# A change to a kernel

A Trainium2 kernel in raw Bass. Each change is traced through the code before it is run; then its result is given, and at the end why.

## The inputs

The reference program's inputs, by name, type and shape:

~~~text
x: float32 [2, 2048, 512]
cond_512: float32 [2, 256]
itok_BxS_0_999: int32 [2, 2048]
itok_BxS_0_4: int32 [2, 2048]
cond_64: float32 [2, 64]
fside_Bx32_0: float32 [2, 32]
mask_BxS_ik0: int32 [2, 2048]
L0_cond_weight: float32 [512, 512]
L0_cond_bias: float32 [512]
L0_cond_affine_w: float32 [512, 256]
L0_cond_affine_b: float32 [512]
L0_attn_alpha: float32 [1, 1, 512]
L0_attn_fc_w: float32 [512, 512]
L0_attn_fc_b: float32 [512]
L0_attn_fc_r_w: float32 [512, 512]
L0_attn_fc_r_b: float32 [512]
L0_attn_fc_i_w: float32 [512, 512]
L0_attn_fc_i_b: float32 [512]
L0_attn_fc_gate_w: float32 [512, 512]
L0_attn_fc_gate_b: float32 [512]
L0_attn_norm_w: float32 [512]
L0_attn_norm2_w: float32 [512]
L0_attn_mlp_gate_w: float32 [1536, 512]
L0_attn_mlp_gate_b: float32 [1536]
L0_attn_mlp_fc_w: float32 [1536, 512]
L0_attn_mlp_fc_b: float32 [1536]
L0_attn_out_w: float32 [512, 1536]
L0_attn_out_b: float32 [512]
L0_cond2_pw_g: float32 [500, 512]
L0_cond2_pw_b: float32 [500, 512]
L0_cond2_cp_g: float32 [5, 512]
L0_cond2_cp_b: float32 [5, 512]
L0_cond2_tm_g: float32 [5, 512]
L0_cond2_tm_b: float32 [5, 512]
L0_cond2_ms_g: float32 [3, 512]
L0_cond2_ms_b: float32 [3, 512]
L0_cond2_mem_W1: float32 [256, 512]
L0_cond2_mem_b1: float32 [512]
L0_cond2_mem_W2: float32 [512, 512]
L0_cond2_mem_b2: float32 [512]
L0_cond2_mem_g: float32 [512]
L0_cond2_mem_be: float32 [512]
L0_cond2_noi_W1: float32 [64, 512]
L0_cond2_noi_b1: float32 [512]
L0_cond2_noi_W2: float32 [512, 512]
L0_cond2_noi_b2: float32 [512]
L0_cond2_noi_g: float32 [512]
L0_cond2_noi_be: float32 [512]
L0_cond2_res_W1: float32 [32, 512]
L0_cond2_res_b1: float32 [512]
L0_cond2_res_W2: float32 [512, 512]
L0_cond2_res_b2: float32 [512]
L0_cond2_res_g: float32 [512]
L0_cond2_res_be: float32 [512]
L0_cond2_int_W1: float32 [3072, 512]
L0_cond2_int_b1: float32 [512]
L0_cond2_int_W2: float32 [512, 512]
L0_cond2_int_b2: float32 [512]
L0_cond2_int_g: float32 [512]
L0_cond2_int_be: float32 [512]
L0_cond2_aw: float32 [6]
L0_ffn_rhs: float32 [512, 512]
~~~

## The kernel

This version passes the check below. Parts that the changes do not touch are left out, as marked.

~~~python
import concourse.bass as bass
from concourse import mybir
from contextlib import ExitStack
F32 = mybir.dt.float32
F32R = mybir.dt.float32r
BF16 = mybir.dt.bfloat16
I32 = mybir.dt.int32
ALU = mybir.AluOpType
ACT = mybir.ActivationFunctionType
AX = mybir.AxisListType
RMAX = bass.bass_isa.ReduceOp.max
P = 128
D = 512
KT = D // P
BATCH, SEQ = 2, 2048
TOK = BATCH * SEQ
BT = 512
NB = TOK // BT
BPB = SEQ // BT
TT = BT // P
# ... lines 21 to 27 left out
MAGIC = 1.5 * 2.0 ** 23
# ... lines 29 to 39 left out
def adaln_attn_ffn_kernel(nc, ins, out):
# ... lines 41 to 46 left out
    with ctx:
        ps = [ctx.enter_context(nc.psum_tensor(f"bank{i}", [P, 512], F32)) for i in range(8)]
# ... lines 49 to 82 left out
def attention_half(nc, block, sems, ps, vec, v, ident, ins, xT, hs2_d):
    mem = ExitStack()
    with mem:
        def sb(name, shape, dt=F32):
            return mem.enter_context(nc.sbuf_tensor(name, shape, dt))
# ... lines 88 to 99 left out
        rstd = sb("rstd1", [P, BT])
# ... lines 101 to 146 left out
        C, HS, R, I = ps[0:2], ps[2:4], ps[4:6], ps[6:8]
# ... lines 148 to 279 left out
        def _(act):
            def x_parts(b, q):
# ... lines 282 to 284 left out
                for k in range(KT):
                    act.activation(xr[:, 0, k, :], xin[:, k, :], ACT.Copy,
                                   scale=cur[:, q, k:k + 1]).then_inc(x_high, 1)
            def y_tile(b, q, m):
# ... lines 289 to 291 left out
                act.activation(y[:, q, m, :], C[m % 2][:], ACT.Identity, scale=cur[:, q, KT + m:KT + m + 1],
                               bias=v("cond_bias", m)).then_inc(y_evac, 1)
# ... lines 294 to 309 left out
            def decay(b, q, m):
# ... lines 311 to 316 left out
                act.activation(ti[:, m % 2, :], I[m % 2][:], ACT.Tanh, scale=0.5,
                               bias=half_b[:, KT + m:KT + m + 1]).then_inc(i_evac, 1)
                act.wait_ge(r_evac, KT * b + m + 1)
                act.wait_ge(scanned, KT * b)
                act.activation(a[:, m, :], tr[:], ACT.Exp, scale=c4[:, m:m + 1],
                               bias=c4[:, m:m + 1]).then_inc(a_exp, 1)
            def body(b, q, nxt, nxt2):
# ... lines 324 to 341 left out
                for m in range(KT):
                    act.wait_ge(a_sq, KT * b + m + 1)
                    act.activation(a2[:, m, :], a2[:, m, :], ACT.Sqrt, scale=-0.25,
                                   bias=quarter).then_inc(q_done, 1)
# ... lines 346 to 358 left out
            def y_early(b, m):
                act.wait_ge(y_ps, KT * b + m + 1)
                act.activation(y[:, b, m, :], YB[b][m][:], ACT.Identity, scale=dem[:, m, 0:1],
                               bias=v("cond_bias", m)).then_inc(y_evac, 1)
# ... lines 363 to 414 left out
        def _(dve):
# ... lines 416 to 429 left out
            def clip(b, q, ms=range(KT)):
                for m in ms:
                    dve.wait_ge(y_evac, KT * b + m + 1)
                    dve.tensor_scalar(y[:, q, m, :], y[:, q, m, :], CLAMP, -CLAMP,
                                      ALU.min, ALU.max).then_inc(y_clip, 1)
# ... lines 435 to 440 left out
            def normalise(b, q):
# ... lines 442 to 446 left out
                for k in range(KT):
                    dve.wait_ge(h_high, KT * b + k + 1)
                    dve.tensor_tensor(hr[:, q, 1, k, :], hf[:, k, :], hr[:, q, 0, k, :].bitcast(F32),
                                      ALU.subtract).then_inc(h_low, 1)
            def tile(b, q, m):
                dve.wait_ge(i_evac, KT * b + m + 1)
                dve.tensor_scalar(ti[:, m % 2, :], ti[:, m % 2, :], 1.0, None, ALU.add).then_inc(i_one, 1)
# ... lines 454 to 457 left out
                dve.scalar_tensor_tensor(out=u[:, m, :], in0=HS[m % 2][:], scalar=v("fc_b", m),
                                         in1=ti[:, m % 2, :], op0=ALU.add, op1=ALU.mult).then_inc(u_done, 1)
                dve.wait_ge(a_exp, KT * b + m + 1)
                dve.tensor_scalar(a[:, m, :], a[:, m, :], 1.0, None, ALU.min).then_inc(a_min, 1)
            def body(b, q, nxt, nxt2):
# ... lines 463 to 482 left out
                for m in range(KT):
# ... lines 484 to 487 left out
                    dve.tensor_tensor_scan(so[:, m, :], a[:, m, :], u[:, m, :], carry[:, m, :],
                                           ALU.mult, ALU.add).then_inc(scanned, 1)
# ... lines 490 to 493 left out
            def split_low(n, ks=range(KT)):
                for k in ks:
# ... lines 496 to 498 left out
                    dve.scalar_tensor_tensor(out=parts[n][:, 1, k], in0=raw[:, n, k], scalar=w_scale(n, k),
                                             in1=parts[n][:, 0, k].bitcast(F32), op0=ALU.mult,
                                             op1=ALU.subtract).then_inc(w_low, 1)
            def prepare():
                done = [0]
                def link(i):
                    done[0] += 1
                    i.then_inc(s_dch, 1)
                    dve.wait_ge(s_dch, done[0])
# ... lines 508 to 522 left out
                for b in range(BATCH):
                    dve.scalar_tensor_tensor(out=sty[:, :, b], in0=pv[:, :, b], scalar=float(WD) ** -0.5,
                                             in1=v("affine_b"), op0=ALU.mult, op1=ALU.add).then_inc(s_sty, 1)
# ... lines 526 to 534 left out
                dve.tensor_scalar(small[:, 20:28], I[1][:, 0:8], 1e-8, None, ALU.add).then_inc(s_dem_in, 1)
# ... lines 536 to 554 left out
def mlp_half(nc, block, sems, handover, ps, v, ident, ins, x_nat, hs2_d, x1_d):
    mem = ExitStack()
    with mem:
        def sb(name, shape, dt=F32):
            return mem.enter_context(nc.sbuf_tensor(name, shape, dt))
# ... lines 560 to 574 left out
        rstd = sb("rstd2", [P, BT])
# ... lines 576 to 602 left out
        def _(sp):
            def load(b, q):
                sp.dma_start(z[:, q], hs2_d[:, :, bass.ts(b, BT)]).then_inc(z_loaded[q], 16)
# ... lines 606 to 614 left out
            def first():
# ... lines 616 to 618 left out
                for n, (src, raw, _, _, _) in enumerate(chunks):
                    sp.dma_start(raw, src).then_inc(w_loaded[n], 16)
                    if n == 0:
                        sp.wait_ge(handover["hs2"], KT * NB)
                        sp.dma_start(hs2_d[:, :, bass.ts(NB - 1, BT)], handover["last"][:]).then_inc(handover["stored"], 16)
# ... lines 624 to 629 left out
        def _(pe):
# ... lines 631 to 636 left out
            def product(b, bank, w, j, done):
# ... lines 638 to 646 left out
                i.then_inc(done, 1)
# ... lines 648 to 703 left out
        def _(act):
# ... lines 705 to 717 left out
            def root(b):
# ... lines 719 to 721 left out
                act.activation(rstd[:], FB[0][:], ACT.Sqrt, bias=eps6[:]).then_inc(rms, 1)
            def h_parts(b):
                if not (isinstance(b, int) and b == 0):
                    act.wait_ge(f_ps, FT * b)
                for k in range(KT):
                    act.wait_ge(h_full, KT * b + k + 1)
                    act.activation(hr[:, 0, k, :], hf[:, k, :], ACT.Copy).then_inc(h_high, 1)
            def body(b, q, prev, nxt):
                for j in range(FT):
# ... lines 731 to 733 left out
                    act.activation(gg[:], G[j % 2][:], ACT.Gelu, bias=v("mlp_gate_b", j)).then_inc(g_evac, 1)
# ... lines 735 to 737 left out
                    act.activation(pr[:, j % 2, 0, :], pf[:], ACT.Copy).then_inc(p_high, 1)
# ... lines 739 to 760 left out
        def _(dve):
# ... lines 762 to 771 left out
            def add_squares(b):
                dve.wait_ge(sq_done, KT * (b + 1))
                dve.tensor_tensor(hf[:, 0, :], hf[:, 0, :], hf[:, 1, :], ALU.add).then_inc(sq_add, 1)
                dve.tensor_tensor(hf[:, 2, :], hf[:, 2, :], hf[:, 3, :], ALU.add).then_inc(sq_add, 1)
                dve.wait_ge(sq_add, 3 * b + 2)
                dve.tensor_tensor(hf[:, 0, :], hf[:, 0, :], hf[:, 2, :], ALU.add).then_inc(sq_add, 1)
            def normalise(b, q):
                dve.wait_ge(rms, b + 1)
                dve.reciprocal(rstd[:], rstd[:]).then_inc(rinv, 1)
                dve.wait_ge(rinv, b + 1)
                for k in range(KT):
                    dve.tensor_tensor(hf[:, k, :], z[:, q, k, :], rstd[:], ALU.mult).then_inc(h_full, 1)
                for k in range(KT):
                    dve.tensor_scalar(z[:, q, k, :], z[:, q, k, :], v("out_b", k), None, ALU.add).then_inc(zb_done, 1)
            def h_low_part(b):
                for k in range(KT):
                    dve.wait_ge(h_high, KT * b + k + 1)
                    dve.tensor_tensor(hr[:, 1, k, :], hf[:, k, :], hr[:, 0, k, :].bitcast(F32),
                                      ALU.subtract).then_inc(h_low, 1)
            def add_hs2(b, t):
# ... lines 792 to 794 left out
                dve.tensor_tensor(xt[:, t, :], T[t][:], xt[:, t, :], ALU.add).then_inc(r2, 1)
            def body(b, q, prev, nxt):
                for j in range(FT):
# ... lines 798 to 801 left out
                    dve.scalar_tensor_tensor(out=pf[:], in0=FB[j % 2][:], scalar=v("mlp_fc_b", j), in1=gg[:],
                                             op0=ALU.add, op1=ALU.mult).then_inc(p_full, 1)
                    dve.wait_ge(p_high, FT * b + j + 1)
                    dve.tensor_tensor(pr[:, j % 2, 1, :], pf[:], pr[:, j % 2, 0, :].bitcast(F32),
                                      ALU.subtract).then_inc(p_low, 1)
# ... lines 807 to 819 left out
                for t in range(TT):
                    dve.wait_ge(r2, TT * b + t + 1)
                    dve.tensor_tensor(xt[:, t, :], A[t][:], xt[:, t, :], ALU.add).then_inc(r1, 1)
# ... lines 823 to 831 left out
def conditioned_ffn(nc, ps, vec, v, ident, ins, x1_d, out_v):
    keep = ExitStack()
    with keep:
        def sb(name, shape, dt=F32):
            return keep.enter_context(nc.sbuf_tensor(name, shape, dt))
# ... lines 837 to 859 left out
        x1t = sb("x1_tiles", [P, TT, D])
        xh = sb("xhat", [P, 2, TT, D])
        hn = sb("h_norm", [P, TT, D])
        gb = sb("pw_rows", [P, 2, 2 * D])
        tT = sb("transposed", [P, 2, BT])
        tf = sb("operand_full", [P, 2, BT])
        ut = sb("u_tiles", [P, TT, D])
# ... lines 867 to 874 left out
        mv = sb("mean_var", [P, 3, TT, 2])
# ... lines 876 to 889 left out
        raw = {0: staged(3 * KT), 1: staged(5 * KT), 5: staged(7 * KT), 2: xh[:, 1], 3: staged(ZR_AT), 4: staged(ZR_AT + KT)}
        wx = staged(KT)
        w2raw = staged(W2_AT + KT)
        rraw = ut
        am = xres
        c_rows = (xres[:, 0], xres[:, 1], rsc[:])
        cv = rq[:].rearrange("p k d -> p (k d)").bitcast(F32)[:, 0:D]
        t_hi = [tT[:, 0].bitcast(F32R), tT[:, 1].bitcast(F32R), tf[:, 0].bitcast(F32R), tf[:, 1].bitcast(F32R)]
# ... lines 898 to 903 stand in the diff
                 "op_high", "op_low", "prod", "t_evac", "qt_ps", "qt_evac", "ff_ps", "ff_evac", "z_ps", "z_tile", "z_full",
                 "z_high", "z_low", "u_ps", "u_evac", "u_st", "u_ag", "u_ve", "u_rs", "u_norm", "u_gain", "u_bias",
                 "amax_done", "scale_done", "inv_done", "q_mul", "q_clip", "q_cast", "added", "x_st", "x_ag", "x_ve",
                 "x_rs", "xh_done", "h_gain", "h_bias", "h_st", "h_ag", "h_ve", "h_rs", "hn_done", "ids_set", "x_fence", "h_fence", "u_fence", "g_fence"]
        S = {n: sem("f_" + n) for n in names}
# ... lines 909 to 924 left out
        steps = [("x", k) for k in range(KT)] + [("h", k) for k in range(KT)]
        for k in range(KT):
            steps += [("t", k), ("s", k)]
        NS = len(steps)
        AHEAD = 2
        LG = 4
# ... lines 931 to 938 stand in the diff
        items = []
        def add_items(s, off):
            o, k = steps[s]
            for kind in fronts[o]:
                if kind == "tx":
                    rel = ("op_low", NS, s, off)
                elif kind in ("th", "tt"):
                    rel = ("t_evac", 2 * KT, k if kind == "th" else KT + k, off)
                else:
                    rel = ("prod", 3 * KT, prod_no(o, k), off)
                items.append((kind, k, rel))
        order = []
        for s in range(NS):
            if s + AHEAD < NS:
                n0 = len(items)
                add_items(s + AHEAD, 0)
# ... lines 955 to 963 left out
        for s in range(AHEAD):
# ... lines 965 to 967 left out
        def number(kind, t):
            return {"tx": ("tx_ps", KT, t), "th": ("th_ps", KT, t), "tt": ("tt_ps", KT, t), "qt": ("qt_ps", TT, t),
                    "ff": ("ff_ps", TT, t), "gh": ("gather_ps", 3 * KT, t), "gt": ("gather_ps", 3 * KT, KT + 2 * t),
                    "gs": ("gather_ps", 3 * KT, KT + 2 * t + 1)}[kind]
        def bank(kind, k):
            return next(bank_of[n] for n, it in enumerate(items) if it[0] == kind and it[1] == k)
        with nc.Block() as block:
            @block.sync
            def _(sp):
                def load(b):
                    sp.dma_start(x1t[:], x1_d[:, bass.ds(TT * b, TT), :]).then_inc(S["x1_loaded"], 16)
                def load_ids(b):
                    sp.dma_start(ids[0:2 * NCP, :], ins["id5"][:, bass.ts(b, BT)].partition_broadcast(2 * NCP))\
                      .then_inc(S["ids_loaded"], 16)
                    sp.dma_start(ids[2 * NCP:NOH, :], ins["id3"][:, bass.ts(b, BT)].partition_broadcast(2 * NMS))\
                      .then_inc(S["ids_loaded"], 16)
                    sp.dma_start(ids[NOH:NR, :], ins["batch_id"][:, bass.ts(b, BT)].partition_broadcast(2 * BATCH))\
                      .then_inc(S["ids_loaded"], 16)
                def tail(b):
# ... lines 987 to 992 left out
                    for t in range(TT):
                        sp.wait_ge(S["added"], TT * (b - 1) + t + 1)
                        sp.dma_start(tile_of(out_v, TT * (b - 1) + t), ut[:, t]).then_inc(stored[t], 16)
                        if t + 2 < TT:
                            residual(t + 2)
                def body(b, q, prev, nxt):
# ... lines 999 to 1004 stand in the diff
                        tail(b)
                def prepare():
                    for name, dst in (("aw", aw[:]), ("states", sT[:]), ("rowid", rowid[:]), ("id_pw", id_all[:]),
                                      ("b16", b16[:])):
                        sp.dma_start(dst, ins[name]).then_inc(ld[name], 16)
# ... lines 1010 to 1031 left out
            def _(pe):
                def item(b, q, n, prev):
                    kind, k, (_, _, _, off) = items[n]
                    m = n - len(ring)
                    while m >= 0 and items[m][0] in ("qt", "ff") and not prev:
                        m -= len(ring)
                    first_ones = isinstance(b, int) and b == 0 and m < 0
# ... lines 1039 to 1049 left out
                def emit(b, q, n):
                    kind, k, _ = items[n]
                    dst = bank_of[n]
                    if kind in ("tx", "th", "tt"):
                        if kind == "tx":
                            src = x1t
                            pe.wait_ge(S["x1_loaded"], 16 * (b + 1))
                        elif kind == "th":
                            src = hn
                            pe.wait_ge(S["hn_done"], TT * (b + 1))
                        else:
                            src = xh[:, q]
                            pe.wait_ge(S["xh_done"], TT * (b + 1))
# ... lines 1063 to 1078 left out
                    i.then_inc(S[number(kind, k)[0]], 1)
                def main(b, s):
# ... lines 1081 to 1086 left out
                    pe.wait_ge(S["op_high"], NS * b + s + 1)
                    pe.wait_ge(S["op_low"], NS * b + s + 1)
# ... lines 1089 to 1097 left out
                def main_last(b):
                    for m in range(KT):
                        for s in range(NS - LG, NS):
                            o, k = steps[s]
                            if m == 0:
                                pe.wait_ge(S["op_high"], NS * b + s + 1)
                                pe.wait_ge(S["op_low"], NS * b + s + 1)
# ... lines 1105 to 1190 left out
                            x = pe.matmul(ps[3][0:NR, :], c_col[:, i, k, :], raw[2 + i][:, k, :], start=False,
                                          stop=i == 2 and k == KT - 1)
                    x.then_inc(cst_ps, 1)
                    pe.wait_ge(tab_done, 3)
# ... lines 1195 to 1216 stand in the diff
                        act.wait_ge(S["z_ps"], (NS - 1) * b + s - 3)
# ... lines 1218 to 1223 stand in the diff
                        act.wait_ge(S["qt_ps"], TT * b + t - 1)
                    act.activation(qb[:, t % 2, :], ut[:, t, :], ACT.Copy, bias=-MAGIC).then_inc(S["q_cast"], 1)
                def q_evac(b, t):
                    act.wait_ge(S["qt_ps"], TT * b + t + 1)
                    if t >= 2:
                        act.wait_ge(S["ff_ps"], TT * b + t - 1)
                    act.activation(qT[:, t % 2].rearrange("p k t -> p (k t)"), bank("qt", t)[:].bitcast(BF16)[:, 0:BT],
                                   ACT.Copy).then_inc(S["qt_evac"], 1)
                def hidden(b):
                    if isinstance(b, int) and b == 0:
                        act.wait_ge(wx_done, KT)
                        act.wait_ge(cst_ps, 1)
                    for m in range(KT):
# ... lines 1237 to 1239 left out
                        else:
                            act.wait_ge(S["op_low"], NS * (b + 1))
                        act.activation(tf[:, m % 2, :], A[m][:], ACT.Silu, bias=v("int_b1", m)).then_inc(S["z_full"], 1)
                        act.wait_ge(S["z_full"], KT * b + m + 1)
                        act.wait_ge(S["u_ps"], TT * b)
                        act.activation(zr[:, 0, m, :], tf[:, m % 2, :], ACT.Copy).then_inc(S["z_high"], 1)
# ... lines 1246 to 1252 stand in the diff
                            q_evac(b - 1, s - QT_AT)
# ... lines 1254 to 1267 stand in the diff
                        act.activation(hid[:, i, :, BATCH * i:BATCH * (i + 1)], hidin[:, i], ACT.Silu).then_inc(hid_done, 1)
                    act.wait_ge(ld["tables"], 48)
                    for t in range(3):
                        act.activation(t_hi[t], stage[:, TAB_AT + t, :], ACT.Copy).then_inc(thi, 1)
                    act.wait_ge(soft, 4)
                    for slot, n in SLOT:
                        act.wait_ge(ld[f"slot{slot}"], 16)
# ... lines 1275 to 1281 stand in the diff
                        act.wait_ge(wx_done, k + 1)
                        act.activation(w1[:, 0, 0, k], wx[:, k], ACT.Copy).then_inc(wx_hi, 1)
                    act.wait_ge(tab_done, 3)
                    act.wait_ge(ld["w2"], 16)
                    act.wait_ge(hid_ps, 1)
                    act.activation(w2[:, 0], w2raw, ACT.Copy).then_inc(w2_hi, 1)
                blocks(act, prepare, body, last)
            @block.gpsimd
            def _(pool):
                def gather(b, t):
                    pool.wait_ge(S["idx_now_done"], b + 1)
                    if not (isinstance(b, int) and b == 0 and t < 2):
                        pool.wait_ge(S["h_bias"], TT * b + max(t - 1, 0))
                    pool.wait_ge(S["g_fence"], TT * b + t)
                    pool.tensor_tensor(fence[:, 3:4], mh4[:, 0:1], mh4[:, 0:1], ALU.mult).then_inc(S["g_fence"], 1)
                    pool.indirect_dma_start(gb[:, t % 2, :], None, ins["pw_gb"][:],
# ... lines 1298 to 1305 stand in the diff
                        pool.wait_ge(S["th_ps"], KT * b)
                        pool.wait_ge(gathered[t % 2], 16 * (2 * b + t // 2 + 1))
                        pool.tensor_tensor(hn[:, t, :], xh[:, q, t, :], gb[:, t % 2, 0:D], ALU.mult).then_inc(S["h_gain"], 1)
                        pool.wait_ge(S["h_gain"], TT * b + t + 1)
                        pool.tensor_tensor(hn[:, t, :], hn[:, t, :], gb[:, t % 2, D:2 * D], ALU.add).then_inc(S["h_bias"], 1)
                        if t + 2 < TT:
                            gather(b, t + 2)
                def tokens(b, q):
                    rsqrt(XS, "x_ve", "x_rs", b)
                    h_rows(b, q)
                    rsqrt(HS, "h_ve", "h_rs", b)
                def tail_gain(b):
                    rsqrt(US, "u_ve", "u_rs", b)
                    for t in range(TT):
                        pool.wait_ge(S["u_norm"], TT * b + t + 1)
                        pool.tensor_tensor(ut[:, t, :], ut[:, t, :], rows[:, 1, :], ALU.mult).then_inc(S["u_gain"], 1)
                        pool.wait_ge(S["u_gain"], TT * b + t + 1)
                        pool.tensor_tensor(ut[:, t, :], ut[:, t, :], rows[:, 2, :], ALU.add).then_inc(S["u_bias"], 1)
                def tail_add(b):
                    for t in range(TT):
                        pool.wait_ge(S["ff_evac"], TT * b + t + 1)
                        pool.wait_ge(res_loaded[t % 2], 16 * (2 * b + t // 2 + 1))
                        pool.tensor_tensor(ut[:, t, :], ut[:, t, :], xres[:, t % 2, :], ALU.add).then_inc(S["added"], 1)
                def body(b, q, prev, nxt):
                    if not prev:
# ... lines 1331 to 1335 left out
                    if prev:
# ... lines 1337 to 1341 left out
                def prepare():
                    gather(0, 0)
                    gather(0, 1)
                    rsqrt(XS, "x_ve", "x_rs", 0)
# ... lines 1346 to 1348 left out
                    rsqrt(HS, "h_ve", "h_rs", 0)
                def last(b):
                    rsqrt(US, "u_ve", "u_rs", b - 1)
                    for t in range(TT):
                        pool.wait_ge(S["u_gain"], TT * (b - 1) + t + 1)
                        pool.tensor_tensor(ut[:, t, :], ut[:, t, :], rows[:, 2, :], ALU.add).then_inc(S["u_bias"], 1)
                blocks(pool, prepare, body, last)
            @block.vector
            def _(dve):
# ... lines 1358 to 1366 left out
                def moments(which, b, src, ready, pre, free, tiles=range(TT)):
                    for t in tiles:
                        dve.wait_ge(S[ready[0]], ready[1](t))
                        if t == 0 and free:
                            dve.wait_ge(S[free[0]], free[1])
                        dve.bn_stats(st[:, which, t, :], src(t)).then_inc(S[pre + "_st"], 1)
                    if TT - 1 not in tiles:
                        return
                    dve.wait_ge(S[pre + "_st"], TT * (b + 1))
                    dve.memset(fence[:, which:which + 1], 0.0).then_inc(S[pre + "_fence"], 1)
                    for t in range(TT):
                        dve.bn_aggr(mv[:, which, t, :], st[:, which, t, :]).then_inc(S[pre + "_ag"], 1)
# ... lines 1379 to 1399 stand in the diff
                        p = prod_no(o, k)
                        dve.wait_ge(S["t_evac"], 2 * KT * b + (k if o == "h" else KT + k) + 1)
                        dve.wait_ge(S["gather_ps"], 3 * KT * b + p + 1)
                        if p >= 2:
                            dve.wait_ge(S["op_low"], NS * b + s - 1)
# ... lines 1405 to 1407 left out
                        dve.tensor_tensor(tf[:, p % 2, :], bank(g, k)[:], tT[:, k % 2, :], ALU.mult).then_inc(S["prod"], 1)
                def front_low(b, s):
                    o, k = steps[s]
                    if o == "x":
                        src = bank("tx", k)[:]
                    else:
                        src = tf[:, prod_no(o, k) % 2, :]
                        dve.wait_ge(S["prod"], 3 * KT * b + prod_no(o, k) + 1)
                    dve.wait_ge(S["op_high"], NS * b + s + 1)
                    dve.tensor_tensor(op[:, s % 4, 1, :], src, op[:, s % 4, 0, :].bitcast(F32),
                                      ALU.subtract).then_inc(S["op_low"], 1)
                def front(b, s):
                    front_product(b, s)
                    front_low(b, s)
                def hidden(b):
                    for m in range(KT):
                        dve.wait_ge(S["z_high"], KT * b + m + 1)
                        dve.tensor_tensor(zr[:, 1, m, :], tf[:, m % 2, :], zr[:, 0, m, :].bitcast(F32),
                                          ALU.subtract).then_inc(S["z_low"], 1)
                def take_u(b):
                    for t in range(TT):
                        dve.wait_ge(S["u_ps"], TT * b + t + 1)
                        if not (isinstance(b, int) and b == 0):
                            dve.wait_ge(stored[t], 16 * b)
# ... lines 1432 to 1439 stand in the diff
                                      apply_absolute_value=True).then_inc(S["amax_done"], 1)
                    dve.wait_ge(S["amax_done"], TT * b + t + 1)
                    dve.tensor_scalar(sc[:, 1, t:t + 1], sc[:, 0, t:t + 1], 1e-12, 1.0 / 127, ALU.max, ALU.mult)\
# ... lines 1443 to 1452 stand in the diff
                def dequantise(b, t):
                    dve.wait_ge(S["ff_ps"], TT * b + t + 1)
                    dve.wait_ge(S["q_cast"], TT * b + t + 1)
                    dve.scalar_tensor_tensor(out=ut[:, t, :], in0=bank("ff", t)[:], scalar=sc[:, 1, t:t + 1],
                                             in1=rsc[:], op0=ALU.mult, op1=ALU.mult).then_inc(S["ff_evac"], 1)
                def body(b, q, prev, nxt):
# ... lines 1459 to 1461 left out
                    for s in range(NS):
                        if s + AHEAD < NS:
                            front_product(b, s + AHEAD)
                            if s < 2:
                                front_low(b, s + AHEAD)
                        if not prev:
# ... lines 1468 to 1496 stand in the diff
                    if nxt:
                        for s in range(AHEAD):
                            front(b + 1, s)
                    take_u(b)
                def prepare():
# ... lines 1502 to 1509 left out
                    dve.tensor_scalar(tmp[:, 0:6], aw[:], tmp[:, 7:8], None, ALU.subtract).then_inc(soft, 1)
# ... lines 1511 to 1521 left out
                    dve.wait_ge(ld["b16"], 16)
                    dve.wait_ge(b16_done, 1)
                    for i, j in enumerate((0, 1, 5)):
# ... lines 1525 to 1531 stand in the diff
                    dve.wait_ge(hid_ps, 1)
                    for b in range(BATCH):
                        dve.tensor_tensor(hidin[:, :, :, b], hid_p[:, :, :, b], b1, ALU.add).then_inc(hid_in, 1)
                    dve.wait_ge(ld["rowid"], 16)
                    dve.wait_ge(thi, 3)
                    dve.scalar_tensor_tensor(out=tables[:, 0:2], in0=tT[:], scalar=rowid[:, 2:3],
                                             in1=stage[:, TAB_AT:TAB_AT + 2, :], op0=ALU.mult, op1=ALU.add).then_inc(tab_done, 1)
                    dve.scalar_tensor_tensor(out=tables[:, 2], in0=tf[:, 0], scalar=rowid[:, 2:3],
                                             in1=stage[:, TAB_AT + 2, :], op0=ALU.mult, op1=ALU.add).then_inc(tab_done, 1)
# ... lines 1541 to 1544 left out
                    dve.tensor_tensor(cv[r6], ps[1][r6, :], c_b2, ALU.add).then_inc(c_chain, 1)
# ... lines 1546 to 1550 left out
                    dve.tensor_scalar(c_mv[r6, 2:3], c_mv[r6, 1:2], 1e-5, None, ALU.add).then_inc(var_in, 1)
                    dve.wait_ge(var_rs, 1)
                    dve.tensor_scalar(cv[r6], cv[r6], c_mv[r6, 0:1], c_mv[r6, 2:3], ALU.subtract, ALU.mult).then_inc(c_chain, 1)
# ... lines 1554 to 1556 left out
                    dve.tensor_tensor(cv[r6], cv[r6], c_be, ALU.add).then_inc(c_chain, 1)
# ... lines 1558 to 1570 left out
                    dve.scalar_tensor_tensor(out=wx, in0=raw[3], scalar=wm[:, 3:4], in1=wx, op0=ALU.mult,
                                             op1=ALU.add).then_inc(wx_part, 1)
                    dve.wait_ge(wx_part, 2)
                    dve.wait_ge(ld["slot4"], 16)
                    for k in range(KT):
                        dve.scalar_tensor_tensor(out=wx[:, k], in0=raw[4][:, k], scalar=wm[:, 4:5], in1=wx[:, k],
                                                 op0=ALU.mult, op1=ALU.add).then_inc(wx_done, 1)
                    dve.wait_ge(thi, 4)
                    dve.scalar_tensor_tensor(out=bias_t[0:NR, :], in0=tf[0:NR, 1, :], scalar=rowid[0:NR, 2:3],
                                             in1=ps[3][0:NR, :], op0=ALU.mult, op1=ALU.add).then_inc(tab_done, 1)
                    for k in range(KT):
                        dve.wait_ge(wx_hi, k + 1)
                        dve.tensor_tensor(w1[:, 0, 1, k], wx[:, k], w1[:, 0, 0, k].bitcast(F32), ALU.subtract)\
                           .then_inc(wx_lo, 1)
                    for s in range(AHEAD):
                        front(0, s)
                def split_low(slot, n):
                    dve.wait_ge(w_hi, n)
                    dve.wait_ge(tb_ps, 1)
                    dve.scalar_tensor_tensor(out=w1[:, n, 1], in0=raw[slot], scalar=wm[:, slot:slot + 1],
                                             in1=w1[:, n, 0].bitcast(F32), op0=ALU.mult, op1=ALU.subtract).then_inc(w_lo, 1)
                def quantise_rhs(part):
                    if part == 0:
                        dve.wait_ge(w2_hi, 1)
                        dve.tensor_tensor(w2[:, 1], w2raw, w2[:, 0].bitcast(F32), ALU.subtract).then_inc(w2_lo, 1)
# ... lines 1596 to 1611 left out
                    dve.tensor_scalar(r, r, MAGIC, None, ALU.add).then_inc(rhs_q, 1)
                    dve.wait_ge(rhs_q, n + 2)
                    dve.tensor_scalar(r, r, MAGIC - 127.0, MAGIC + 127.0, ALU.max, ALU.min).then_inc(rhs_q, 1)
                    dve.wait_ge(rhs_q, n + 3)
                    dve.tensor_scalar(rq[:, k, :], r, MAGIC, None, ALU.subtract).then_inc(rhs_q, 1)
# ... lines 1617 to 1630 stand in the diff
                            dve.wait_ge(S["ff_evac"], TT * c + r + 1)
                            dve.wait_ge(res_loaded[r % 2], 16 * (2 * c + r // 2 + 1))
                            dve.tensor_tensor(ut[:, r, :], ut[:, r, :], xres[:, r % 2, :], ALU.add).then_inc(S["added"], 1)
                blocks(dve, prepare, body, last)
# ... lines 1635 to 1695 left out
~~~

## The check

Each version is built for the chip and then run in the instruction-level simulator with its race detector on. The run must end, and the outputs must be finite and agree with the reference within bounds. A version can fail by a data race, a semaphore race, a deadlock, NaN or inf, wrong values, a read of memory that it has not written, or a refusal by the build. The simulator fills memory that was never written with NaN and refuses most reads of bytes that still belong to an earlier tile.

## Change 1, to the kernel above

~~~diff
--- before.py
+++ after.py
@@ -898,6 +898,7 @@
         SLOT = [(0, 1), (1, 2), (5, 3)]
         rstd = sb("rstds", [P, 3, TT])
         sc = sb("token_scale", [P, 3, TT])
+        shift = sb("mean_shift", [P, 3, TT])
         XS, HS, US = 0, 1, 2
         A, ring = ps[0:4], ps[4:8]
         names = ["x1_loaded", "ids_loaded", "oh_done", "idx_now_done", "tx_ps", "th_ps", "tt_ps", "gather_ps",
@@ -931,8 +932,8 @@
         fronts = {"x": ["tx"], "h": ["th", "gh"], "t": ["tt", "gt"], "s": ["gs"]}
         OPER = {"x": 0, "h": 1, "t": 2, "s": 3}
         LAG = 3
-        SC_AT = 3
-        X_AT, H_AT = 1, 10
+        U_AT, SC_AT, MUL_AT, CLIP_AT = 2, 4, 5, 6
+        X_AT, XC_AT, H_AT = 1, 7, 10
         QT_AT, FF_AT = 8, 10
         def prod_no(o, k):
             return {"h": k, "t": KT + 2 * k, "s": KT + 2 * k + 1}[o]
@@ -999,6 +1000,7 @@
                     if nxt:
                         sp.wait_ge(S["tx_ps"], KT * (b + 1))
                         sp.wait_ge(S["oh_done"], b + 1)
+                        sp.wait_ge(S["xh_done"], TT * (b + 1))
                         load(b + 1)
                         load_ids(b + 1)
                     if prev:
@@ -1195,22 +1197,24 @@
                 blocks(pe, prepare, body, last)
             @block.scalar
             def _(act):
-                def front(b, q, s):
+                def take_transposed(b, s):
+                    o, k = steps[s]
+                    if o in ("h", "t"):
+                        kind = "th" if o == "h" else "tt"
+                        act.wait_ge(S[kind + "_ps"], KT * b + k + 1)
+                        if o == "h" and k < 2:
+                            act.wait_ge(S["prod"], 3 * KT * b)
+                        elif o == "t" and k >= 2:
+                            act.wait_ge(S["prod"], 3 * KT * b + prod_no("s", k - 2) + 1)
+                        else:
+                            act.wait_ge(S["prod"], 3 * KT * b + prod_no("h", k - 2 if o == "h" else k + 2) + 1)
+                        act.activation(tT[:, k % 2, :], bank(kind, k)[:], ACT.Copy).then_inc(S["t_evac"], 1)
+                def front_high(b, s):
                     o, k = steps[s]
                     if o == "x":
                         act.wait_ge(S["tx_ps"], KT * b + k + 1)
                         src = bank("tx", k)[:]
                     else:
-                        if o in ("h", "t"):
-                            kind = "th" if o == "h" else "tt"
-                            act.wait_ge(S[kind + "_ps"], KT * b + k + 1)
-                            if o == "h" and k < 2:
-                                act.wait_ge(S["prod"], 3 * KT * b)
-                            elif o == "t" and k >= 2:
-                                act.wait_ge(S["prod"], 3 * KT * b + prod_no("s", k - 2) + 1)
-                            else:
-                                act.wait_ge(S["prod"], 3 * KT * b + prod_no("h", k - 2 if o == "h" else k + 2) + 1)
-                            act.activation(tT[:, k % 2, :], bank(kind, k)[:], ACT.Copy).then_inc(S["t_evac"], 1)
                         act.wait_ge(S["prod"], 3 * KT * b + prod_no(o, k) + 1)
                         src = tf[:, prod_no(o, k) % 2, :]
                     if s >= 4:
@@ -1218,6 +1222,25 @@
                     elif not (isinstance(b, int) and b == 0):
                         act.wait_ge(S["z_tile"], KT * b)
                     act.activation(op[:, s % 4, 0, :], src, ACT.Copy).then_inc(S["op_high"], 1)
+                def centre(which, b, t, src, dst, pre, done):
+                    act.wait_ge(S[pre + "_rs"], 2 * (b + 1))
+                    act.activation(dst, src, ACT.Identity, scale=rstd[:, which, t:t + 1],
+                                   bias=shift[:, which, t:t + 1]).then_inc(S[done], 1)
+                def x_centre(b, q, ts=range(TT)):
+                    if not (isinstance(b, int) and b == 0):
+                        act.wait_ge(S["tt_ps"], KT * (b - 1))
+                    for t in ts:
+                        centre(XS, b, t, x1t[:, t, :], xh[:, q, t, :], "x", "xh_done")
+                def h_centre(b, ts=range(TT)):
+                    for t in ts:
+                        centre(HS, b, t, hn[:, t, :], hn[:, t, :], "h", "hn_done")
+                def u_centre(b, ts=range(TT)):
+                    for t in ts:
+                        centre(US, b, t, ut[:, t, :], ut[:, t, :], "u", "u_norm")
+                def q_mul(b, t):
+                    act.wait_ge(S["inv_done"], TT * b + t + 1)
+                    act.activation(ut[:, t, :], ut[:, t, :], ACT.Copy, scale=sc[:, 2, t:t + 1],
+                                   bias=MAGIC).then_inc(S["q_mul"], 1)
                 def q_cast(b, t):
                     act.wait_ge(S["q_clip"], TT * b + t + 1)
                     if t >= 2:
@@ -1246,7 +1269,19 @@
                 def body(b, q, prev, nxt):
                     for s in range(NS):
                         if s + AHEAD < NS:
-                            front(b, q, s + AHEAD)
+                            take_transposed(b, s + AHEAD)
+                        if prev and U_AT <= s < U_AT + 2:
+                            u_centre(b - 1, [2 * (s - U_AT), 2 * (s - U_AT) + 1])
+                        if prev and MUL_AT <= s < MUL_AT + TT:
+                            q_mul(b - 1, s - MUL_AT)
+                        if nxt and XC_AT <= s < XC_AT + 2:
+                            x_centre(b + 1, 1 - q, [2 * (s - XC_AT), 2 * (s - XC_AT) + 1])
+                        if s + AHEAD < NS:
+                            front_high(b, s + AHEAD)
+                        if not prev and s == 0:
+                            h_centre(0)
+                        if nxt and s >= NS - 2:
+                            h_centre(b + 1, [2 * (s - NS + 2), 2 * (s - NS + 2) + 1])
                         if prev and QT_AT - 1 <= s < QT_AT - 1 + TT:
                             q_cast(b - 1, s - QT_AT + 1)
                         if prev and QT_AT <= s < QT_AT + TT:
@@ -1254,14 +1289,17 @@
                     hidden(b)
                     if nxt:
                         for s in range(AHEAD):
-                            front(b + 1, 1 - q, s)
+                            front_high(b + 1, s)
                 def last(b):
+                    u_centre(b - 1)
                     for t in range(TT):
+                        q_mul(b - 1, t)
                         q_cast(b - 1, t)
                         q_evac(b - 1, t)
                 def prepare():
                     act.wait_ge(soft, 2)
                     act.activation(tmp[:, 0:6], tmp[:, 0:6], ACT.Exp, accum_out=tmp[:, 6:7]).then_inc(exps, 1)
+                    x_centre(0, 0)
                     act.wait_ge(hid_in, BATCH)
                     act.wait_ge(b16_done, 1)
                     for i in range(3):
@@ -1275,7 +1313,7 @@
                         act.activation(w1[:, n, 0], raw[slot], ACT.Copy, scale=wm[:, slot:slot + 1]).then_inc(w_hi, 1)
                     act.wait_ge(vec_ps, 1)
                     for s in range(AHEAD):
-                        front(0, 0, s)
+                        front_high(0, s)
                     act.wait_ge(cst_ps, 1)
                     act.activation(t_hi[3][0:NR], ps[3][0:NR, :], ACT.Copy).then_inc(thi, 1)
                     for k in range(KT):
@@ -1298,8 +1336,10 @@
                                             bass.IndirectOffsetOnAxis(ap=idx[:, t:t + 1], axis=0))\
                         .then_inc(gathered[t % 2], 16)
                 def rsqrt(which, ready, done, b):
-                    pool.wait_ge(S[ready], b + 1)
+                    pool.wait_ge(S[ready], 2 * (b + 1))
                     pool.tensor_tensor(rstd[:, which, :], rstd[:, which, :], mh4[:, 0:TT], ALU.pow).then_inc(S[done], 1)
+                    pool.wait_ge(S[done], 2 * b + 1)
+                    pool.tensor_tensor(shift[:, which, :], shift[:, which, :], rstd[:, which, :], ALU.mult).then_inc(S[done], 1)
                 def h_rows(b, q):
                     for t in range(TT):
                         pool.wait_ge(S["xh_done"], TT * b + t + 1)
@@ -1379,21 +1419,11 @@
                     dve.wait_ge(S[pre + "_fence"], b + 1)
                     dve.wait_ge(S[pre + "_ag"], TT * (b + 1))
                     dve.tensor_scalar(rstd[:, which, :], mv[:, which, :, 1], 1e-5, None, ALU.add).then_inc(S[pre + "_ve"], 1)
-                def centre(which, b, src, dst, pre, done, tiles=range(TT)):
-                    dve.wait_ge(S[pre + "_rs"], b + 1)
-                    for t in tiles:
-                        dve.tensor_scalar(dst(t), src(t), mv[:, which, t, 0:1], rstd[:, which, t:t + 1],
-                                          ALU.subtract, ALU.mult).then_inc(S[done], 1)
+                    dve.tensor_scalar(shift[:, which, :], mv[:, which, :, 0], -1.0, None, ALU.mult).then_inc(S[pre + "_ve"], 1)
                 def x_moments(b, tiles=range(TT)):
                     moments(XS, b, lambda t: x1t[:, t, :], ("x1_loaded", lambda t: 16 * (b + 1)), "x", ("xh_done", TT * b), tiles)
-                def x_centre(b, q, tiles=range(TT)):
-                    if not (isinstance(b, int) and b == 0):
-                        dve.wait_ge(S["tt_ps"], KT * (b - 1))
-                    centre(XS, b, lambda t: x1t[:, t, :], lambda t: xh[:, q, t, :], "x", "xh_done", tiles)
                 def h_moments(b, tiles=range(TT)):
                     moments(HS, b, lambda t: hn[:, t, :], ("h_bias", lambda t: TT * b + t + 1), "h", ("hn_done", TT * b), tiles)
-                def h_centre(b, tiles=range(TT)):
-                    centre(HS, b, lambda t: hn[:, t, :], lambda t: hn[:, t, :], "h", "hn_done", tiles)
                 def front_product(b, s):
                     o, k = steps[s]
                     if o != "x":
@@ -1432,8 +1462,6 @@
                         dve.tensor_tensor(ut[:, t, :], A[t][:], rows[:, 0, :], ALU.add).then_inc(S["u_evac"], 1)
                 def u_moments(b):
                     moments(US, b, lambda t: ut[:, t, :], ("u_evac", lambda t: TT * b + t + 1), "u", None)
-                def u_centre(b):
-                    centre(US, b, lambda t: ut[:, t, :], lambda t: ut[:, t, :], "u", "u_norm")
                 def scale(b, t):
                     dve.wait_ge(S["u_bias"], TT * b + t + 1)
                     dve.tensor_reduce(sc[:, 0, t:t + 1], ut[:, t, :], op=ALU.max, axis=AX.X,
@@ -1443,10 +1471,7 @@
                        .then_inc(S["scale_done"], 1)
                     dve.wait_ge(S["scale_done"], TT * b + t + 1)
                     dve.reciprocal(sc[:, 2, t:t + 1], sc[:, 1, t:t + 1]).then_inc(S["inv_done"], 1)
-                def quantise(b, t):
-                    dve.wait_ge(S["inv_done"], TT * b + t + 1)
-                    dve.tensor_scalar(ut[:, t, :], ut[:, t, :], sc[:, 2, t:t + 1], MAGIC, ALU.mult, ALU.add)\
-                       .then_inc(S["q_mul"], 1)
+                def clip(b, t):
                     dve.wait_ge(S["q_mul"], TT * b + t + 1)
                     dve.tensor_scalar(ut[:, t, :], ut[:, t, :], MAGIC - 127.0, MAGIC + 127.0, ALU.max, ALU.min)\
                        .then_inc(S["q_clip"], 1)
@@ -1468,29 +1493,22 @@
                             if s == 0:
                                 h_moments(0)
                                 split_low(*SLOT[0])
-                                h_centre(0)
                             elif 2 <= s < 4:
                                 split_low(*SLOT[s - 1])
                             elif 4 <= s < 10:
                                 quantise_rhs(s - 4)
                         if prev and s == 0:
                             u_moments(b - 1)
-                        if prev and s == 1:
-                            u_centre(b - 1)
                         if nxt and X_AT <= s < X_AT + TT:
                             x_moments(b + 1, [s - X_AT])
-                        if nxt and X_AT + TT <= s < X_AT + TT + 2:
-                            x_centre(b + 1, 1 - q, [2 * (s - X_AT - TT), 2 * (s - X_AT - TT) + 1])
                         if prev and SC_AT <= s < SC_AT + TT:
                             scale(b - 1, s - SC_AT)
-                        if prev and 6 <= s < 6 + TT:
-                            quantise(b - 1, s - 6)
+                        if prev and CLIP_AT <= s < CLIP_AT + TT:
+                            clip(b - 1, s - CLIP_AT)
                         if prev and FF_AT + 1 <= s < FF_AT + 1 + TT:
                             dequantise(b - 1, s - FF_AT - 1)
                         if nxt and H_AT <= s < H_AT + TT:
                             h_moments(b + 1, [s - H_AT])
-                        if nxt and s in (NS - 2, NS - 1):
-                            h_centre(b + 1, [2 * (s - NS + 2), 2 * (s - NS + 2) + 1])
                         if s >= 2 and s + AHEAD < NS:
                             front_low(b, s + AHEAD)
                     hidden(b)
@@ -1525,7 +1543,6 @@
                         dve.tensor_scalar(b_col[:, i, :, 0:NOH], b16[:, i], wm[:, j:j + 1], None, ALU.mult)\
                            .then_inc(b16_done, 1)
                     x_moments(0)
-                    x_centre(0, 0)
                     a = VEC["b1_0"][0]
                     b1 = vec[:, a:a + 3 * KT].rearrange("p (i k) -> p i k", i=3)
                     hid_p = ps[0][:, 0:6 * KT].rearrange("p (i k b) -> p i k b", i=3, b=BATCH)
@@ -1617,14 +1634,13 @@
                 def last(b):
                     c = b - 1
                     u_moments(c)
-                    u_centre(c)
                     for t in range(TT):
                         dve.wait_ge(S["u_norm"], TT * c + t + 1)
                         dve.tensor_tensor(ut[:, t, :], ut[:, t, :], rows[:, 1, :], ALU.mult).then_inc(S["u_gain"], 1)
                     for t in range(TT + LAG):
                         if t < TT:
                             scale(c, t)
-                            quantise(c, t)
+                            clip(c, t)
                         if t >= LAG:
                             r = t - LAG
                             dequantise(c, r)
~~~

### Trace

1. The diff in order.
 - New `shift` [P,3,TT] fp32, 48 bytes per partition.
 - Slot constants: U_AT 2, SC_AT 3 to 4, MUL_AT 5, CLIP_AT 6, XC_AT 7.
 - sync: `load(b+1)` also waits `xh_done`.
 - scalar: `front` splits into `take_transposed` and `front_high`; it gains `centre`, `x_centre`, `h_centre`, `u_centre` and `q_mul`, with calls in `body`, `last` and `prepare`.
 - gpsimd: `rsqrt` waits for 2 and adds a shift product; `*_rs` rises by 2 per block.
 - vector: `moments` writes `shift` and a second `*_ve`; the centres and the quantising multiply go, `clip` stays.

2. Algebra and operands. `shift` becomes -mean, then -mean*rstd; `Identity` gives x*rstd - mean*rstd, the old result. Both pointer operands are [P,1] fp32 SBUF slices, the form `y_tile` uses. `q_mul` is Copy with a pointer scale and immediate MAGIC, and the Trainium skill's ScalarE page gives func(scale*in+bias) with one rounding. That still rounds to an integer at MAGIC, and the clip follows. The pool operands are SBUF only.

3. Do the semaphore counts agree? For b=0 the vector engine raises `x_ve` to 1 (rstd) and 2 (shift), and pool waits 2. The pow raises `x_rs` to 1, pool waits 2*0+1, and the product raises it to 2; `centre` waits 2. For b=1 the values are 4, 3 and 4. Only one engine raises each semaphore, and the printed lines leave no reader on the old scale.

4. Who protects `rstd` and `shift` against the next block now that scalar reads them? `x_moments(b)` waits `xh_done` TT*b, at 4 for b=1: all four centres of block 0. The h form waits `hn_done` TT*b. For u the `free` is None. However, `take_u(b)` waits `stored[t]` 16*b before its `u_evac`, and that store follows `added`, which follows the chain from `u_norm`. Block b-1's centres are therefore finished before u_moments(b) writes. All three close.

5. `x1t`: scalar now reads it in `x_centre(b)`, and sync loads b+1 over it. The new wait `xh_done` TT*(b+1) is 4 for b=0, met in prepare; PE reads are covered by `tx_ps`, vector reads through the moments chain. Can it cycle? Block b's centres run in body b-1, which does not need load b+1. It closes.

6. `xh`: `x_centre(1, 1)` writes `xh[:,1]`, which is `raw[2]`. Its own `tt_ps` wait is 0. The staged readers are the vector `wx` chain and the PE matmul on `raw[2 + i]`. Scalar's prepare waited `wx_done` and `cst_ps` 1 after those, so they are ordered. For b+1=2, `tt_ps` KT covers the PE reads, and pool's reads in `h_rows` precede the `h_rs` that scalar already waited on.

7. `hn` and `ut` in place. Scalar's `h_centre` waits `h_rs` 2(b+1), behind `h_ve`, behind bn_stats, behind `h_bias`. Pool's next write waits `th_ps` after PE, which waits `hn_done`. For `ut`: u_norm, pool gain and bias, vector reduce, `inv_done`, scalar multiply, `q_mul`, vector clip, `q_clip`, cast. Each handover has its wait.

8. Does prepare block? Scalar sits in `x_centre(0, 0)` before `hid_in`. It needs `x_rs` 2 from pool, so `x_moments(0)` from vector, which comes before vector's `hid_ps` wait. Vector's softmax needs `exps`, issued by scalar earlier. The old vector centre also blocked ahead of `hid_in`, so nothing before it can have depended on later scalar work. Body 0, s=0: scalar casts x2, which vector's `front_low(0,2)` needs, then waits `h_rs`; vector goes on to h_moments(0) and pool answers. No cycle.

9. A middle body, by steps.
 - s=0: u_moments.
 - s=2: scalar evacuates h0, centres u tiles 0 and 1, then casts h0; vector's `front_low` waits only after its own product. At s=3 tiles 2 and 3 follow.
 - s=4: vector x_moments[3] and scale(0), which needs pool's `u_bias`, so scalar's u_norm from s=2.
 - s=5: scalar q_mul(0) meets `inv_done` of s=4. Its `t_evac` for h3 is issued before it, so vector's front_product(7) is not held.
 - s=6: clip(0) meets that `q_mul`. s=7: q_cast(0) meets that clip. s=8: q_mul(3) meets scale(3) of s=7; clip(3) is s=9, q_cast(3) s=10.
 - s=7, 8: x_centre needs pool's `x_rs`, behind `x_ve` of s=4 and the tail gain, which needs `u_ve` of s=0 and u_norm. h_moments starts at s=10 on pool's h rows from `xh_done`; its last, at s=13, precedes h_centre at s=14.

10. Pool's body order is in left-out lines. The old vector waited `u_rs` at s=1, before the last `x_moments`, and `h_bias` at s=10, before the first dequantise at s=11. So the passing code already needed the gain, then tokens, then the addition; that order serves step 9.

11. `last`: could `clip(3)` now hold vector off `dequantise(0)` in a cycle? `clip(3)` needs q_mul(3), which scalar issues after q_evac(2); that needs `qt_ps` 3 and `ff_ps` 1. Neither qt 0 to 2 nor ff 0 can wait on evacuation of ff 0 itself: qt 0 and qt 1 come before it on PE, and qt 2 uses another bank of the ring. The old scalar order also put q_cast(3) after q_evac(2), so ff 0 already came before qt 3 on PE. PE's lines there are left out, but that ordering follows. It closes.

12. `tT` after the split: each `take_transposed` stays ahead of its own `front_high`; the two bare `front_high` loops run s=0 and 1, both "x", which have no transpose to take. All t_evac counts remain.

13. No fault was found. The riskiest new access is scalar's read of `shift` and `rstd` for u against the next block's vector write, with no `free` wait; `dve.wait_ge(stored[t], 16 * b)` closes it. The forecast is a pass, with the residue in left-out pool and PE order.

Verdict before the run: it passes the check (chance of passing: 88 in 100).

### Result

The version passed the check. It also gave the right result on a Trainium2 chip.

## Why change 1 passed

A near version deadlocked:

~~~text
DeadlockException: Deadlock detected!
simulate(): machine quiescent with 29 timeline(s) still parked — deadlock:
  core 0 I-10016: parked on SemWait { wait: SyncWait { sync_type: semaphore, id: 146, ant_name: Some("f_h_ve"), wait_mode: sem_ge_imm, wait_value: Some(2), wait_reg: None }, receive_overhead_ns: 35 }
  core 0 I-10518: parked on SemWait { wait: SyncWait { sync_type: semaphore, id: 108, ant_name: Some("f_op_high"), wait_mode: sem_ge_imm, wait_value: Some(3), wait_reg: None }, receive_overhead_ns: 7 }
[cut]
~~~

From that version to this one:

~~~diff
--- before.py
+++ after.py
@@ -1271,6 +1271,4 @@
                         if s + AHEAD < NS:
                             take_transposed(b, s + AHEAD)
-                        if not prev and s == 0:
-                            h_centre(0)
                         if prev and U_AT <= s < U_AT + 2:
                             u_centre(b - 1, [2 * (s - U_AT), 2 * (s - U_AT) + 1])
@@ -1281,4 +1279,6 @@
                         if s + AHEAD < NS:
                             front_high(b, s + AHEAD)
+                        if not prev and s == 0:
+                            h_centre(0)
                         if nxt and s >= NS - 2:
                             h_centre(b + 1, [2 * (s - NS + 2), 2 * (s - NS + 2) + 1])
~~~

The change could most easily have broken at s = 0 of the first body, where scalar now owns the h centring. Vector issues `front_low(b, s + AHEAD)` for step 2 before `h_moments(0)`. That call waits `op_high` for NS*0 + 2 + 1 = 3, and the third increment comes from scalar's `front_high(b, s + AHEAD)`. `h_centre(0)` waits `h_rs` 2; pool raises it only after `h_ve` 2, which vector raises inside `h_moments(0)`. The passing version issues `front_high` first and `h_centre(0)` second, so vector gets its third `op_high` and goes on.

The near version has `h_centre(0)` ahead of `front_high`. Scalar waits for `h_rs`, pool for `h_ve`, vector for `op_high`, and the increment vector needs stands behind scalar's own wait. The message shows two of these waits: `f_h_ve` at 2 (I-10016, likely pool's `rsqrt(HS, "h_ve", "h_rs", 0)`) and `f_op_high` at 3 (I-10518, likely vector's subtraction). Scalar's entry is cut. The deciding rule, that each of these engines takes its work in issue order so the cycle cannot open, is the Trainium skill's: its page on PSUM gives the ScalarE, VectorE and GpSimdE queues as strict FIFO.

The trace in hindsight. The forecast was right. Step 8 decided it: "scalar casts x2, which vector's `front_low(0,2)` needs, then waits `h_rs`" is exactly the order that the near version reverses. Recounted: `op_high` 3, `h_ve` 2, `h_rs` 2, and the slots of step 9 all agree. 

Step 13 named the u form of `shift` as the riskiest access; the near run shows the tighter place was the one in step 8.

Steps 10 and 11 infer pool's body order and the PE's last-block order from waits around left-out lines, and part of step 6 and step 8 rests on left-out prepare lines. The pass settles those for the simulator, and the right result on the chip agrees.

To carry over. When work that waits on another engine's statistics moves to a different queue, list what that queue issues after the new wait, and check that the engine producing the statistics needs none of it first, especially in the first trip, where the order differs from later trips.
